# A change to a kernel

A Trainium2 kernel in Tile. Each change is traced through the code before it is run; then its result is given, and at the end why.

## The inputs

From the reference program:

~~~python
kernel_name = 'mk_adj_resnorm_d4_adj_256_1f9602'
~~~

The reference program's inputs, by name, type and shape:

~~~text
x: float32 [4096, 256]
adj: float32 [4096, 4096]
L0_gnn_W: float32 [512, 256]
L0_gnn_b: float32 [256]
L1_gnn_W1: float32 [64, 256]
L1_gnn_W2: float32 [64, 64]
L1_gnn_W3: float32 [64, 256]
L1_gnn_U1: float32 [2, 256, 256]
L1_gnn_U2: float32 [2, 256, 256]
L1_gnn_ln_g: float32 [256]
L1_gnn_ln_b: float32 [256]
L2_gnn_weight: float32 [513, 256]
L2_gnn_bias: float32 [256]
L3_gnn_W: float32 [256, 256]
L3_gnn_b: float32 [256]
~~~

## The kernel

This version passes the check below. Parts that the changes do not touch are left out, as marked.

~~~python
import math
from contextlib import ExitStack, nullcontext
import numpy as np
import concourse.bass as bass
import concourse.tile as tile
from concourse import mybir
from concourse.masks import make_identity
from concourse._compat import with_exitstack
F32 = mybir.dt.float32
I32 = mybir.dt.int32
U8 = mybir.dt.uint8
F32R = mybir.dt.float32r
AF = mybir.ActivationFunctionType
ALU = mybir.AluOpType
AX = mybir.AxisListType
PSUM = bass.MemoryType.PSUM
DRAM = bass.MemoryType.DRAM
P = 128
D = 256
DA = 64
STEPS = 2
TOP_P = 0.9
LN_EPS = 1e-5
UPPER = -4096
BITS_HI = 0x3F800001
ALL_BITS = 30
NG = 16
PROBES = 5
LATER = (1, 4)
KEPT = 16
MATCHES_LATER = 3
MATCHES = 1
PAD = 8 * MATCHES_LATER
AIM = 0.65
TINY = 1e-18
@with_exitstack
def gnn_stack(ctx, tc, x, adjt, adjn, w0, b0, w1, w2t, w3t, u1t, u2t, ln_g, ln_b, w2, b2, w3, b3, out):
    nc = tc.nc
    N = x.shape[0]
    NT = N // P
    LC = min(512, N)
    NLC = N // LC
    JP = min(8, NT)
    NJP = NT // JP
    J0 = min(4, NT)
    BITS_LO = int(np.array(0.09 / N, np.float32).view(np.int32))
    const = ctx.enter_context(tc.tile_pool(name="const", bufs=1))
    xpool = ctx.enter_context(tc.tile_pool(name="xpool", bufs=1))
    hpool = ctx.enter_context(tc.tile_pool(name="hpool", bufs=1))
    work = ctx.enter_context(tc.tile_pool(name="work", bufs=2))
    dram = ctx.enter_context(tc.tile_pool(name="dram", bufs=1, space=DRAM))
    ps_two = ctx.enter_context(tc.tile_pool(name="ps_two", bufs=1, space=PSUM))
    ps_acc = ctx.enter_context(tc.tile_pool(name="ps_acc", bufs=1, space=PSUM))
    ps_tr = ctx.enter_context(tc.tile_pool(name="ps_tr", bufs=2, space=PSUM))
    ps_lg = ctx.enter_context(tc.tile_pool(name="ps_lg", bufs=2, space=PSUM))
    mm_bank = ps_two.tile([P, 2, D], F32, name="mm_bank")
    acc_bank = ps_two.tile([P, 2, D], F32, name="acc_bank")
    turns = {"mm": 0, "acc": 0}
    def half(bank):
        turns[bank] ^= 1
        return (mm_bank if bank == "mm" else acc_bank)[:, turns[bank], :]
    def load_bcast(pool, src, name):
        t = pool.tile([P, src.shape[0]], F32, name=name)
        nc.scalar.dma_start(t, src[None, :].to_broadcast([P, src.shape[0]]))
        return t
    keys = ExitStack()
    kS = keys.enter_context(tc.tile_pool(name="keys", bufs=1)).tile([P, N], F32R, name="kS")
    ident = const.tile([P, P], F32, name="ident")
    make_identity(nc, ident)
    ones_col = const.tile([P, 1], F32, name="ones_col")
    nc.vector.memset(ones_col, 1.0)
    mhalf = const.tile([P, 1], F32, name="mhalf")
    nc.vector.memset(mhalf, -0.5)
    rs = const.tile([P, NT], F32, name="rs")
    dinv = const.tile([P, NT], F32, name="dinv")
    nef = const.tile([P, NT], F32, name="nef")
    wq_sb = const.tile([P, 2, 2 * DA], F32, name="wq_sb")
    w3t_sb = const.tile([P, 2, 2 * DA], F32, name="w3t_sb")
    x1_d = dram.tile([N, D], F32, name="x1_d")
    x1b_d = dram.tile([N, D], F32, name="x1b_d")
    x2_d = dram.tile([N + P, D], F32, name="x2_d")
    x3_d = dram.tile([N, D], F32, name="x3_d")
    xa_d = dram.tile([N + P, D], F32, name="xa_d")
    xf_d = dram.tile([N, D], F32, name="xf_d")
    list_d = [dram.tile([N + P, 1], I32, name=f"list{n}_d") for n in range(STEPS)]
    adj8_d = [dram.tile([P, NT, P], U8, name=f"adj8_{it}_d") for it in range(NT)]
    h_d = dram.tile([N + P, D], F32, name="h_d")
    k_d = dram.tile([N + P, P], F32, name="k_d")
    blank = const.tile([P, NT], I32, name="blank")
    nc.gpsimd.iota(blank, pattern=[[1, NT]], base=0, channel_multiplier=NT)
    nc.vector.tensor_scalar(blank, blank, P - 1, None, op0=ALU.bitwise_and)
    nc.vector.tensor_scalar(blank, blank, float(N), None, op0=ALU.add)
    for t in list_d:
        nc.sync.dma_start(t[:N, :].rearrange("(p k) o -> p (k o)", k=NT), blank)
    def rows(t, it):
        return t[it * P : (it + 1) * P, :]
    def all_rows(t):
        return t.rearrange("(t p) d -> p t d", p=P)
    def load_w(pool, src, name):
        t = pool.tile([P, src.shape[0] // P, src.shape[1]], F32, name=name)
        nc.scalar.dma_start(t, src.rearrange("(c p) o -> p c o", p=P))
        return t
    def adj_piece(pool, src, it, c, tag, jp=JP, bufs=4):
        t = pool.tile([P, jp, P], F32R, tag=tag, name=f"{tag}_{it}_{c}", bufs=bufs)
        nc.gpsimd.dma_start(t, src[it, :, c * jp : (c + 1) * jp, :])
        return t
    def split(up, dst, src):
        nc.vector.tensor_scalar(up, src.bitcast(I32), UPPER, None, op0=ALU.bitwise_and)
        nc.scalar.copy(dst[:, :, :D], up.bitcast(F32))
        nc.vector.tensor_sub(dst[:, :, D:], src, up.bitcast(F32))
    def load_halves(scratch, src, queue):
        xh = hpool.tile([P, NT, 2 * D], F32R, tag="H", name="xh")
        W = J0 * D
        for c in range(NT // J0):
            s = slice(c * J0, (c + 1) * J0)
            t, up = (scratch[:, k * W : (k + 1) * W].rearrange("p (j d) -> p j d", d=D) for k in (c % 2, 2 + c % 2))
            if queue is None:
                t = src[:, s, :]
            else:
                queue.dma_start(t, all_rows(src)[:, s, :])
            split(up.bitcast(I32), xh[:, s, :], t)
        return xh
    def adj_matmul(pool, acc, it, halves, jp, each=None):
        for c in range(NT // jp):
            a = adj_piece(pool, adjt, it, c, "adjt", jp)
            for j in range(jp):
                jt = c * jp + j
                nc.tensor.matmul(acc, a[:, j, :], halves(jt), start=(jt == 0), stop=(jt == NT - 1))
            if each is not None:
                each(c, a)
    def transposed(*srcs):
        n = 2 * len(srcs)
        ps = ps_tr.tile([P, 4, P], F32, tag="tr", name="tr")
        for s, src in enumerate(srcs):
            for c in range(2):
                nc.tensor.transpose(ps[:, 2 * s + c, :], src[:, c * P : (c + 1) * P], ident)
        t = work.tile([P, 4, P], F32, tag="xt", name="xt")
        turns["xt"] = nc.scalar.copy(t[:, :n, :], ps[:, :n, :])
        return t
    def ln_stats(t):
        st = work.tile([P, 6], F32, tag="bn6", name="bn6")
        nc.vector.bn_stats(st, t)
        mv = work.tile([P, 2], F32, tag="bn2", name="bn2")
        nc.vector.bn_aggr(mv, st)
        ve = work.tile([P, 1], F32, tag="ve", name="ve")
        nc.vector.tensor_scalar(ve, mv[:, 1:2], LN_EPS, None, op0=ALU.add)
        r = work.tile([P, 1], F32, tag="rstd", name="rstd")
        nc.gpsimd.tensor_tensor(r, ve, mhalf, op=ALU.pow)
        return mv, r
    def ln_apply(dst, t, stats):
        mv, r = stats
        nc.vector.tensor_scalar(dst, t, mv[:, 0:1], r, op0=ALU.subtract, op1=ALU.mult)
    def upper(ps):
        up = work.tile([P, P], I32, tag="upk", name="upk", bufs=1)
        nc.vector.tensor_scalar(up, ps.bitcast(I32), UPPER, None, op0=ALU.bitwise_and)
        return up.bitcast(F32)
    def make_keys(xt, dst):
        ps = ps_lg.tile([P, 512], F32, tag="lg", name="k_ps")
        for c in range(2):
            nc.tensor.matmul(ps[:, :P], w3t_sb[:, c, :], xt[:, c, :], start=(c == 0), stop=(c == 1))
        up = upper(ps[:, :P])
        nc.scalar.copy(dst[:DA, :], up[:DA, :])
        nc.vector.tensor_sub(dst[DA:, :], ps[DA:, :P], up[DA:, :])
    with tc.tile_pool(name="l0", bufs=1) as l0, tc.tile_pool(name="l0w", bufs=2) as l0w:
        x0h = load_halves(l0.tile([P, 4 * J0 * D], F32, name="scratch"), x, nc.scalar)
        w0_sb = load_w(l0, w0, "w0_sb")
        lb_sb = load_bcast(l0, ln_b, "lb_sb")
        b0_sb = load_bcast(l0, b0, "b0_sb")
        w1_sb = l0.tile([DA, D], F32, name="w1_sb")
        nc.scalar.dma_start(w1_sb, w1)
        w2t_sb = l0.tile([DA, DA], F32, name="w2t_sb")
        nc.scalar.dma_start(w2t_sb, w2t)
        for c in range(2):
            ps = half("mm")
            nc.tensor.matmul(ps[:, :DA], w1_sb[:, c * P : (c + 1) * P], w2t_sb, start=True, stop=True)
            for h in range(2):
                nc.scalar.copy(wq_sb[:, c, h * DA : (h + 1) * DA], ps[:, :DA])
        for h in range(2):
            nc.scalar.dma_start(w3t_sb[:, :, h * DA : (h + 1) * DA], w3t.rearrange("(c p) o -> p c o", p=P))
        x1 = xpool.tile([P, NT, D], F32, tag="X", name="x1")
        deg1 = l0.tile([P, NT], F32, name="deg1")
        def l0_main(it):
            acc = ps_acc.tile([P, 512], F32, tag=("acc", "nef")[it % 2], name="acc")
            W = J0 * P
            sums = l0w.tile([P, W], F32, tag="sums", name="sums")
            pieces = []
            def partial(c, a):
                pieces.append(a)
                a = a.bitcast(F32).rearrange("p j i -> p (j i)")
                for k in range(0, JP * P, W):
                    if c == 0 and k == W:
                        nc.vector.tensor_add(sums, a[:, :W], a[:, W : 2 * W])
                    elif c > 0:
                        nc.vector.tensor_add(sums, sums, a[:, k : k + W])
                if c + 1 == NJP:
                    for k in (W // 2, W // 4):
                        nc.vector.tensor_add(sums[:, :k], sums[:, :k], sums[:, k : 2 * k])
            adj_matmul(l0w, acc, it, lambda jt: x0h[:, jt, :], JP, partial)
            return acc, sums, pieces
        def l0_bytes(it, pieces):
            with tc.issue_after(turns["xt"].ins) if it > 0 else nullcontext():
                for c, a in enumerate(pieces):
                    a8 = l0w.tile([P, JP, P], U8, tag="a8", name="a8")
                    nc.scalar.copy(a8, a.bitcast(F32))
                    nc.sync.dma_start(adj8_d[it][:, c * JP : (c + 1) * JP, :], a8)
        def l0_degrees(it, sums):
            pd = half("acc")
            nc.tensor.matmul(pd[:, 0:1], sums[:, :P], ones_col, start=True, stop=True)
            deg = pd[:, 0:1]
            rd = work.tile([P, 1], F32, tag="rdeg", name="rdeg")
            nc.vector.tensor_scalar(rd, deg, 1.0, None, op0=ALU.max)
            nc.vector.reciprocal(rd, rd)
            d1 = deg1[:, it : it + 1]
            nc.vector.tensor_scalar(d1, deg, 1.0, None, op0=ALU.add)
            nc.vector.reciprocal(rs[:, it : it + 1], d1)
            return rd
        def l0_agg(acc, rd):
            agg = l0w.tile([P, D], F32, tag="agg", name="agg")
            nc.scalar.activation(agg, acc[:, :D], AF.Copy, scale=rd)
            nc.vector.scalar_tensor_tensor(agg, acc[:, D:], rd, agg, op0=ALU.mult, op1=ALU.add)
            return agg
        def l0_end(it, agg):
            xi = l0w.tile([P, D], F32, tag="x0i", name="x0i")
            nc.scalar.dma_start(xi, rows(x, it))
            xt = transposed(xi, agg)
            ps = half("mm")
            for c in range(4):
                nc.tensor.matmul(ps, xt[:, c, :], w0_sb[:, c, :], start=(c == 0), stop=(c == 3))
            t = l0w.tile([P, D], F32, tag="t", name="t")
            nc.vector.tensor_add(t, ps, b0_sb)
            nc.vector.scalar_tensor_tensor(t, t, 0.0, xi, op0=ALU.max, op1=ALU.add)
            ln_apply(x1[:, it, :], t, ln_stats(t))
            x1b = l0w.tile([P, D], F32, tag="x1b", name="x1b")
            nc.vector.tensor_add(x1b, x1[:, it, :], lb_sb)
            nc.sync.dma_start(rows(x1_d, it), x1[:, it, :])
            nc.sync.dma_start(rows(x1b_d, it), x1b)
        def l0_keys(it):
            make_keys(transposed(x1[:, it, :]), kS[:, it * P : (it + 1) * P])
        acc = None
        for it in range(NT + 1):
            if it >= 1:
                agg = l0_agg(acc, l0_degrees(it - 1, sums))
            if it < NT:
                acc, sums, adj_pieces = l0_main(it)
            if it >= 3:
                l0_keys(it - 3)
            if it >= 1:
                l0_end(it - 1, agg)
            if it < NT:
                l0_bytes(it, adj_pieces)
        nc.gpsimd.tensor_tensor(dinv, deg1, mhalf.to_broadcast([P, NT]), op=ALU.pow)
        l0_keys(NT - 2)
        l0_keys(NT - 1)
    with tc.tile_pool(name="l1", bufs=1, reuse_waits="tile") as l1:
        cur = {"late": False, "n": 0, "nef_done": False}
        FIRST = [[range(k * NT // 16, (k + 1) * NT // 16) for k in range(2)]]
        FIRST.append([range(5 * NT // 32, 8 * NT // 32), range(8 * NT // 32, 11 * NT // 32)])
        ones_sq = l1.tile([P, P], F32, name="ones_sq")
        nc.vector.memset(ones_sq, 1.0)
        before = l1.tile([P, P], F32, name="before")
        nc.gpsimd.affine_select(before, ones_sq, pattern=[[1, P]], compare_op=ALU.is_gt, fill=0.0, base=0,
                                channel_multiplier=-1)
        ident_r = l1.tile([P, P], F32R, name="ident_r")
        nc.vector.tensor_copy(ident_r, ident)
        upto = l1.tile([P, PAD], F32, name="upto")
        nc.gpsimd.iota(upto, pattern=[[1, PAD]], base=0, channel_multiplier=0, allow_small_or_imprecise_dtypes=True)
        spare = l1.tile([P, 1], F32, name="spare")
        nc.gpsimd.iota(spare, pattern=[[0, 1]], base=N, channel_multiplier=1, allow_small_or_imprecise_dtypes=True)
        spare0 = l1.tile([P, 1], F32, name="spare0")
        nc.vector.memset(spare0, 0.0)
        ids = l1.tile([P, NT], I32, name="ids")
        nc.gpsimd.iota(ids, pattern=[[P, NT]], base=0, channel_multiplier=1)
        slots_of = [l1.tile([P, NT], I32, name=f"slots{n}") for n in range(STEPS)]
        def load_u(n):
            for name, src in (("u1", u1t), ("u2", u2t)):
                t = l1.tile([P, 2, D], F32, tag=name, name=name)
                nc.scalar.dma_start(t, src[n].rearrange("(c p) o -> p c o", p=P))
                cur[name] = t
        def query(xi, xt=None):
            if xt is None:
                xt = transposed(xi)
            ps = half("mm")
            for c in range(2):
                nc.tensor.matmul(ps[:, :P], wq_sb[:, c, :], xt[:, c, :], start=(c == 0), stop=(c == 1))
            up = upper(ps[:, :P])
            q = [work.tile([P, P], F32R, tag=f"q{k}", name=f"q{k}", bufs=3) for k in range(2)]
            nc.scalar.copy(q[0], up)
            nc.vector.tensor_sub(q[1], ps[:, :P], up)
            return q
        def first_queries(src):
            qs = []
            for i in range(2):
                t = work.tile([P, D], F32, tag="h", name="xq")
                nc.sync.dma_start(t, rows(src, i))
                qs.append(query(t))
            return qs
        def logits_chunk(l, q, c):
            s = slice(c * LC, (c + 1) * LC)
            pl = ps_lg.tile([P, 512], F32, tag="lg", name="lg")
            for k in range(2):
                nc.tensor.matmul(pl[:, :LC], q[k], kS[:, s], start=(k == 0), stop=(k == 1))
            nc.scalar.copy(l[:, s], pl[:, :LC])
        def logits_in(l):
            nc.vector.memset(l[:, N:], -1.0)
            return l
        def small(tag, w=1, dt=F32, bufs=2):
            if cur["late"]:
                return cur["lw"].tile([P, w], dt, tag=tag, name=f"{tag}_l", bufs=2 if w == 1 else 1)
            return work.tile([P, w], dt, tag=tag, name=tag, bufs=bufs)
        GW = max(N // NG, 8)
        ngr = N // GW
        def groups(src, dst, ngr=ngr):
            for g in range(ngr):
                nc.vector.max(dst[:, 8 * g : 8 * g + 8], src[:, g * GW : (g + 1) * GW])
        NQ = 4
        QW = N // NQ
        spare_row = l1.tile([P, 4 * QW], U8, name="spare_row")
        no_e = spare_row[:, 4 * P : 4 * P + QW]
        def sparse(st):
            return cur["n"] == 0 and st["tile"] is not None
# ... lines 321 to 333 left out
        def peak_groups(st):
            st["cand"] = cand = small("cand", 8 * ngr, bufs=1)
            groups(st["e"], cand)
            st["m"] = m = small("m")
            nc.vector.tensor_reduce(m, cand, axis=AX.X, op=ALU.max)
            nc.vector.tensor_scalar(m, m, -1.0, None, op0=ALU.mult)
            st["base"] = None
        def peak(st):
            st["m"] = m = small("m")
            nc.vector.tensor_reduce(m, st["e"][:, :N], axis=AX.X, op=ALU.max)
            nc.vector.tensor_scalar(m, m, -1.0, None, op0=ALU.mult)
# ... lines 345 to 384 left out
        def tops(st, rounds):
            cand = st["cand"]
            W = 8 * rounds
# ... lines 388 to 398 left out
        def pick(st, rounds):
            top, thr, base = st["top"], st["thr"], st["base"]
            W = 8 * rounds
# ... lines 402 to 434 left out
        def whole(st, kept):
            nc.vector.tensor_scalar(kept, kept, 1e-12, None, op0=ALU.max)
            st["sc"] = sc = small("sc")
            nc.vector.reciprocal(sc, kept)
# ... lines 439 to 487 left out
        def settle(st, loop=False):
# ... lines 489 to 495 left out
            M = 8 * (MATCHES if st["base"] is None else MATCHES_LATER)
# ... lines 497 to 512 left out
        def gather(st, k):
            st["G"][k] = g = cur["w"].tile([P, D], F32, tag="G", name="G", bufs=8)
            nc.gpsimd.indirect_dma_start(
                out=g, out_offset=None, in_=x1_d, in_offset=bass.IndirectOffsetOnAxis(ap=st["at"][:, k : k + 1], axis=0))
        GP = LC // P
        def neighbours(n, i, g, acc_r, pn, xf):
            if g % 2 == 0:
                cur["a8"] = cur["w"].tile([P, 2 * GP, P], U8, tag="adj8", name="adj8", bufs=3)
                nc.sync.dma_start(cur["a8"], adj8_d[i][:, g * GP : (g + 2) * GP, :])
            a = cur["w"].tile([P, GP, P], F32R, tag="adjq", name="adjq", bufs=2)
# ... lines 523 to 528 left out
            if pn is not None:
                if g % (NLC // 2) == 0:
                    cur["b8"] = cur["w"].tile([P, NT // 2, P], U8, tag="adjn8", name="adjn8", bufs=2)
                    nc.gpsimd.dma_start(cur["b8"], adjn[i, :, g * GP : g * GP + NT // 2, :])
                b = cur["w"].tile([P, GP, P], F32R, tag="adjn", name="adjn", bufs=2)
# ... lines 534 to 539 left out
        def r_acc(i):
            return ps_acc.tile([P, 512], F32, tag=("acc", "nef")[i % 2 if cur["nef_done"] else 0], name="acc_r", bufs=1)
        def r_end(i, acc_r, pn):
            xf_new = work.tile([P, D], F32, tag="xf_new", name="xf_new", bufs=1)
            nc.scalar.activation(xf_new, acc_r[:, :D], AF.Copy, scale=rs[:, i : i + 1])
            nc.vector.scalar_tensor_tensor(xf_new, acc_r[:, D:], rs[:, i : i + 1], xf_new, op0=ALU.mult, op1=ALU.add)
            if pn is not None:
                junk = spare_row.bitcast(F32)[:, :P]
                nc.vector.scalar_tensor_tensor(junk, pn[:, :P], 1.0, ident, op0=ALU.mult, op1=ALU.mult,
                                               accum_out=nef[:, i : i + 1])
            nc.sync.dma_start(rows(xf_d, i), xf_new)
        def r_product(n, i, xf):
            acc_r, pn = r_acc(i), None
            if n == 0:
                pn = ps_acc.tile([P, 512], F32, tag="nef", name="nef_ps", bufs=1)
            for g in range(NLC):
                neighbours(n, i, g, acc_r, pn, xf)
            r_end(i, acc_r, pn)
        def pieces(n, st, nxt, ops, rs_now=()):
            G = GP
# ... lines 560 to 566 left out
            if with_r:
                i, = rs_now
                acc_r, pn = r_acc(i), None
                if n == 0:
                    pn = ps_acc.tile([P, 512], F32, tag="nef", name="nef_ps", bufs=1)
            ats = {}
            def turn(g):
                ps = ps_tr.tile([P, 4, P], F32, tag="tr", name="at_ps")
                for j in range(G):
                    nc.tensor.transpose(ps[:, j, :], e[:, (g * G + j) * P : (g * G + j + 1) * P], ident)
                at = cur["w"].tile([P, G, P], F32, tag="at", name="at", bufs=2)
                ats[g] = at
                nc.scalar.copy(at[:, :G, :], ps[:, :G, :])
            if st is not None and not few:
                turn(0)
            for g in range(NLC):
                if nxt is not None:
                    logits_chunk(nxt["e"], nxt["q"], g)
                if few:
                    per = KEPT // NLC
                    for k in range(g * per, (g + 1) * per):
                        if k % 4 == 0:
                            dg = cur["w"].tile([P, 4, P], F32, tag="at", name="dg", bufs=2)
# ... lines 590 to 608 left out
            else:
                xa_new = work.tile([P, D], F32, tag="xa_new", name="xa_new", bufs=1)
                nc.scalar.activation(xa_new, acc_a, AF.Copy, scale=st["sc"])
                if n + 1 < STEPS:
                    put(xa_d, st, xa_new)
                st["xa"] = xa_new
            if with_r:
                r_end(i, acc_r, pn)
        def put(dst, st, t):
            if "to" in st:
                nc.gpsimd.indirect_dma_start(
                    out=dst, out_offset=bass.IndirectOffsetOnAxis(ap=st["to"][:, 0:1], axis=0), in_=t, in_offset=None)
            else:
                nc.sync.dma_start(rows(dst, st["tile"]), t)
        def fetch(n, st):
            i = st["tile"]
            for key, src in (("xf", xf_d), ("res", h_d if n else x1_d), ("x1", x1b_d)):
                if n == 0 and (key == "x1" or key == "res" and i is not None):
                    continue
                if i is None:
                    st[key] = gathered(src, st, key)
                else:
                    st[key] = work.tile([P, D], F32, tag=key, name=key, bufs=1)
                    nc.sync.dma_start(st[key], rows(src, i))
            if n == 0 and i is not None:
                st["res"] = cur["xa"][:, i, :]
        def gathered(src, st, tag):
            t = work.tile([P, D], F32, tag=tag, name=tag, bufs=1)
            nc.gpsimd.indirect_dma_start(
                out=t, out_offset=None, in_=src[:N, :], in_offset=bass.IndirectOffsetOnAxis(ap=st["from"][:, 0:1], axis=0))
            return t
        def mix(n, st):
            xt = transposed(st["xf"], st["xa"])
            ps = half("mm")
            for c in range(4):
                u = cur["u1" if c < 2 else "u2"]
                nc.tensor.matmul(ps, xt[:, c, :], u[:, c % 2, :], start=(c == 0), stop=(c == 3))
            h = work.tile([P, D], F32, tag="h", name="h")
            nc.vector.tensor_add(h, ps, st["res"])
            if n + 1 < STEPS:
                put(h_d, st, h)
                ps = half("mm")
                for c in range(2):
                    nc.tensor.matmul(ps[:, :P], xt[:, 2 + c, :], w3t_sb[:, c, :], start=(c == 0), stop=(c == 1))
                up = upper(ps[:, :P])
                kt = work.tile([P, P], F32, tag="kt", name="kt", bufs=1)
                nc.scalar.copy(kt[:, :DA], up[:, :DA])
                nc.vector.tensor_sub(kt[:, DA:], ps[:, DA:P], up[:, DA:])
                put(k_d, st, kt)
            return h
        def after(n, st):
            def s1():
                st["h"] = mix(n, st)
            def s2():
                h = st["h"]
                mv, r = ln_stats(h)
                nc.vector.scalar_tensor_tensor(h, h, mv[:, 0:1], cur["g"], op0=ALU.subtract, op1=ALU.mult)
                nc.vector.scalar_tensor_tensor(h, h, r, st["x1"], op0=ALU.mult, op1=ALU.add)
                ln_apply(h, h, ln_stats(h))
                put(x2_d, st, h)
            return [s1] if n + 1 < STEPS else [s1, s2]
        def take_rows(n, slots, e):
            st = {"tile": None, "e": logits_in(e)}
            st["to"] = to = small("to", 1, I32)
            nc.sync.dma_start(to, list_d[n][slots, :])
            st["from"] = fr = small("from", 1, I32)
            nc.vector.tensor_scalar(fr, to, float(N - 1), None, op0=ALU.min)
            return st, gathered(xa_d if n else x1_d, st, "xf_new")
        def all_logits(st, q):
            for c in range(NLC):
                logits_chunk(st["e"], q, c)
        def put_off(n, k, e, later):
            base = work.tile([P, 1], F32, tag="base", name="base", bufs=2)
            nc.vector.tensor_scalar(base, later["base"], float((k + 1) * P), None, op0=ALU.max)
            later["base"] = base
            st, xg = take_rows(n, slice(k * P, (k + 1) * P), e)
            yield
            q = query(xg)
# ... lines 687 to 703 left out
        def left_over(n, e, later):
            count = work.tile([P, 1], I32, tag="count_l", name="count_l", bufs=1)
            nc.vector.tensor_scalar(count, later["base"], float(P - 1 - LATER[n] * P), 0.0, op0=ALU.add, op1=ALU.max)
            nc.vector.tensor_scalar(count, count, P.bit_length() - 1, None, op0=ALU.arith_shift_right)
            v = nc.values_load(count[0:1, 0:1], min_val=0, max_val=NT - LATER[n])
            with tc.For_i(0, v, 1) as k:
# ... lines 710 to 715 left out
                for _ in settle(st, True):
                    pass
                pieces(n, st, None, {})
                for f in after(n, st):
                    f()
                cur["late"] = False
        def run_step(n, es):
            later = {"base": spare0}
            tiles = {}
            last = []
            jobs = []
            def advance(job):
                cur["late"] = True
                st = next(job["stages"], "end")
                cur["late"] = False
                if st == "end":
                    return True
                if st is not None:
                    job["st"] = st
                return False
            def finish(job, last):
                while not advance(job):
                    pass
                ops = {}
                for k, fs in enumerate(last):
                    ops[k + 1] = fs
                cur["late"] = True
                pieces(n, job["st"], None, ops)
                cur["late"] = False
                return [[f] for f in after(n, job["st"])]
            starts = {min((k + 1) * NT // LATER[n] - 1, NT - 2): k for k in range(LATER[n])}
            for i in range(-2, NT):
                st = tiles.pop(i, None)
                cd = tiles.get(i + 1)
                nxt = None
                if i + 2 < NT:
                    nxt = {"tile": i + 2, "q": cur["qs"].pop(0), "e": logits_in(es[i % 2]), "later": later, "G": {}}
                    tiles[i + 2] = nxt
                if i + 1 == NT:
                    for fs in last:
                        for f in fs:
                            f()
                    last = []
                    left_over(n, es[NT % 2], later)
                ops = {}
                def at(g, f, *args):
                    ops.setdefault(g, []).append(lambda: f(*args))
                for g, fs in zip((1, 2), last):
                    for f in fs:
                        at(g, f)
                if 0 < i + 2 < NT - 1:
                    turned = []
                    g = 1 if n else 6
                    at(g - 1, lambda i, turned: turned.append(transposed(cur["xa"][:, i + 3, :])), i, turned)
                    at(g, lambda turned: cur["qs"].append(query(None, turned[0])), turned)
                if cd is not None:
                    peak_groups(cd)
                    at(1, exp_rows, cd)
                for job in jobs:
                    at(1, advance, job)
                if cd is not None:
                    rounds = 8 if n else KEPT // 8
                    at(2, tops, cd, rounds)
# ... lines 779 to 783 left out
                    else:
                        at(5, lambda cd: [None for _ in settle(cd)], cd)
                for job in jobs:
                    if n and i + 1 == NT:
                        at(4, advance, job)
                    at(6, advance, job)
                if i + 1 == NT and n == 0:
                    cur["next"] = load_halves(es[1 - NT % 2], xf_d, nc.sync)
                if i < 0:
                    now = FIRST[n][i + 2]
                else:
                    now = [i + 2] if FIRST[n][1][-1] < i + 2 < NT else []
                pieces(n, st, nxt, ops, now)
                last = [[f] for f in after(n, st)] if st is not None else []
                if i in starts:
                    k = starts[i]
                    if len(jobs) > (i == NT - 2):
                        last = finish(jobs.pop(0), last)
                    e = es[NT % 2] if k + 1 == LATER[n] else es[2]
                    jobs.append({"stages": put_off(n, k, e, later)})
                    if i < NT - 2:
                        advance(jobs[-1])
            if n == 0:
                for fs in last:
                    for f in fs:
                        f()
                last = []
                cur["late"] = True
                fetch(n, jobs[0]["st"])
                cur["late"] = False
                cur["nef_done"] = True
                for i in range(FIRST[1][0][0]):
                    r_product(1, i, cur["next"])
            for job in jobs:
                last = finish(job, last)
            for fs in last:
                for f in fs:
                    f()
        for n in range(STEPS):
            cur["n"] = n
            with tc.tile_pool(name=f"step{n}", bufs=2, reuse_waits="tile") as cur["w"], \
                    tc.tile_pool(name=f"late{n}", bufs=1, reuse_waits="tile") as cur["lw"]:
                es = [cur["w"].tile([P, N + PAD], F32, tag=f"e{k}", name="e", bufs=1) for k in range(2 + n)]
                if n == 0:
                    cur["xa"] = x1
                    cur["qs"] = [query(x1[:, i, :]) for i in range(2)]
                    cur["xf"] = load_halves(es[1], x1, None)
                else:
                    cur["g"] = load_bcast(cur["lw"], ln_g, "g_sb")
                    cur["qs"] = first_queries(xa_d)
                    k_rows = es[1][:, :N].rearrange("p (t d) -> p t d", d=P)
                    for c in range(NLC):
                        s = slice(c * GP, (c + 1) * GP)
                        nc.sync.dma_start(k_rows[:, s, :], all_rows(k_d[:N, :])[:, s, :])
                        ps = ps_tr.tile([P, 4, P], F32, tag="tr", name="kt_ps")
                        for j in range(GP):
                            nc.tensor.transpose(ps[:, j, :], k_rows[:, c * GP + j, :], ident)
                        k = kS[:, c * LC : (c + 1) * LC].rearrange("p (j d) -> p j d", d=P)
                        (nc.vector.tensor_copy if c % 2 else nc.scalar.copy)(k, ps[:, :GP, :])
                    cur["xf"] = cur.pop("next")
                    cur["xa"] = xa = xpool.tile([P, NT, D], F32, tag="X", name="xa")
                    for c in range(NJP):
                        s = slice(c * JP, (c + 1) * JP)
                        nc.scalar.dma_start(xa[:, s, :], all_rows(xa_d[:N, :])[:, s, :])
                load_u(n)
                run_step(n, es)
    keys.close()
    with tc.tile_pool(name="l23", bufs=1, reuse_waits="tile") as l23:
        w2_sb = load_w(l23, w2[: 2 * D, :], "w2_sb")
        w2e_sb = load_bcast(l23, w2[2 * D, :], "w2e_sb")
        b2_sb = load_bcast(l23, b2, "b2_sb")
        w3_sb = load_w(l23, w3, "w3_sb")
        b3_sb = load_bcast(l23, b3, "b3_sb")
        x2h = load_halves(l23.tile([P, 4 * J0 * D], F32, name="scratch"), x2_d[:N, :], nc.sync)
        yh = [pool.tile([P, NT // 2, 2 * D], F32R, tag="X", name=f"yh{k}") for k, pool in enumerate((xpool, l23))]
        dinv2 = l23.tile([P, NT], F32, name="dinv2")
        nc.vector.tensor_mul(dinv2, dinv, dinv)
        def main(it, halves):
            acc = ps_acc.tile([P, 512], F32, tag=("acc", "nef")[it % 2], name="acc")
            adj_matmul(l23, acc, it, halves, JP)
            return acc
        def l2_end(it, acc):
            nn = l23.tile([P, D], F32, tag="agg", name="agg", bufs=2)
            nc.scalar.copy(nn, acc[:, :D])
            nc.vector.tensor_add(nn, nn, acc[:, D:])
            xi = l23.tile([P, D], F32, tag="res", name="x2i", bufs=2)
            nc.sync.dma_start(xi, rows(x2_d, it))
            xt = transposed(xi, nn)
            ps = half("mm")
            for c in range(4):
                nc.tensor.matmul(ps, xt[:, c, :], w2_sb[:, c, :], start=(c == 0), stop=(c == 3))
            nc.vector.tensor_add(xi, xi, b2_sb)
            t = l23.tile([P, D], F32, tag="t", name="t", bufs=2)
            nc.vector.scalar_tensor_tensor(t, w2e_sb, nef[:, it : it + 1], ps, op0=ALU.mult, op1=ALU.add)
            nc.vector.tensor_add(t, t, xi)
            x3 = l23.tile([P, D], F32, tag="h", name="x3", bufs=2)
            ln_apply(x3, t, ln_stats(t))
            nc.sync.dma_start(rows(x3_d, it), x3)
            y = l23.tile([P, 1, D], F32, tag="y", name="y", bufs=2)
            nc.vector.tensor_scalar(y[:, 0, :], x3, dinv[:, it : it + 1], None, op0=ALU.mult)
            up = l23.tile([P, 1, D], I32, tag="up", name="up", bufs=2)
            split(up, yh[2 * it // NT][:, it % (NT // 2), None, :], y)
        def l3_end(it, acc):
            x3 = l23.tile([P, D], F32, tag="res", name="x3i", bufs=2)
            nc.sync.dma_start(x3, rows(x3_d, it))
            a = l23.tile([P, D], F32, tag="agg", name="agg", bufs=2)
            nc.scalar.activation(a, acc[:, :D], AF.Copy, scale=dinv[:, it : it + 1])
            nc.vector.scalar_tensor_tensor(a, acc[:, D:], dinv[:, it : it + 1], a, op0=ALU.mult, op1=ALU.add)
            nc.vector.scalar_tensor_tensor(a, x3, dinv2[:, it : it + 1], a, op0=ALU.mult, op1=ALU.add)
            xt = transposed(a)
            ps = half("mm")
            for c in range(2):
                nc.tensor.matmul(ps, xt[:, c, :], w3_sb[:, c, :], start=(c == 0), stop=(c == 1))
            t = l23.tile([P, D], F32, tag="t", name="t", bufs=2)
            nc.vector.tensor_add(t, ps, b3_sb)
            nc.vector.scalar_tensor_tensor(t, t, 0.0, x3, op0=ALU.max, op1=ALU.add)
            o = l23.tile([P, D], F32, tag="h", name="o", bufs=2)
            ln_apply(o, t, ln_stats(t))
            nc.sync.dma_start(rows(out, it), o)
        for halves, end in ((lambda jt: x2h[:, jt, :], l2_end), (lambda jt: yh[2 * jt // NT][:, jt % (NT // 2), :], l3_end)):
            acc = None
            for it in range(NT):
                new = main(it, halves)
                if acc is not None:
                    end(it - 1, acc)
                acc = new
            end(NT - 1, acc)
def kernel(x, adj, L0_gnn_W, L0_gnn_b, L1_gnn_W1, L1_gnn_W2, L1_gnn_W3, L1_gnn_U1, L1_gnn_U2,
           L1_gnn_ln_g, L1_gnn_ln_b, L2_gnn_weight, L2_gnn_bias, L3_gnn_W, L3_gnn_b):
    import concourse.bacc as bacc
    from concourse.bass_utils import run_bass_kernel_spmd
    x = np.asarray(x)[::-1]
    adj = np.asarray(adj)[::-1, ::-1]
    n = adj.shape[0]
    blocks = adj.reshape(n // P, P, n // P, P)
    ins = {
        "x": x,
        "adjt": blocks.transpose(0, 3, 2, 1),
        "adjn": blocks.transpose(2, 1, 0, 3),
        "w0": L0_gnn_W,
        "b0": L0_gnn_b,
        "w1": L1_gnn_W1,
        "w2t": np.asarray(L1_gnn_W2).T,
        "w3t": np.asarray(L1_gnn_W3).T,
        "u1t": np.asarray(L1_gnn_U1).transpose(0, 2, 1),
        "u2t": np.asarray(L1_gnn_U2).transpose(0, 2, 1),
        "ln_g": L1_gnn_ln_g,
        "ln_b": L1_gnn_ln_b,
        "w2": L2_gnn_weight,
        "b2": L2_gnn_bias,
        "w3": L3_gnn_W,
        "b3": L3_gnn_b,
    }
    nc = bacc.Bacc("TRN2", target_bir_lowering=False, num_devices=1)
    arrays, args = {}, []
    for name, a in ins.items():
        a = np.ascontiguousarray(a)
        arrays[f"in_{name}"] = a
        args.append(nc.dram_tensor(f"in_{name}", a.shape, mybir.dt.from_np(a.dtype), kind="ExternalInput").ap())
    out = nc.dram_tensor("out", (n, D), F32, kind="ExternalOutput").ap()
    with tile.TileContext(nc) as tc:
        gnn_stack(tc, *args, out)
    r = run_bass_kernel_spmd(nc, [arrays], core_ids=[0])
    return r.results[0]["out"][::-1]
~~~

## The check

Each version is built for the chip and then run in the instruction-level simulator with its race detector on. The run must end, and the outputs must be finite and agree with the reference within bounds. A version can fail by a data race, a semaphore race, a deadlock, NaN or inf, wrong values, a read of memory that it has not written, or a refusal by the build. The simulator fills memory that was never written with NaN and refuses most reads of bytes that still belong to an earlier tile. Tile gives a tile its slot at its first write; tiles of one tag take their slots in the order in which the code first writes them, while other ready work may be reordered; a deadlock over slots is found when the kernel is built. The race detector takes semaphore waits and drains, with what follows from them, as order. Queue order serves between TensorE's matmuls and transposes, except in the row-tile case below; on another engine it does not order a compute instruction's write after an earlier compute instruction's read, whatever the distance. It also counts as data races, when nothing orders them, two engines on one PSUM bank and 32-partition quadrant, reads included; two matmuls from different row tiles of one tiling mode into one bank and quadrant; and two Pool instructions in which different Q7 cores both read or both write the same 16 partitions, the cores being counted from each operand's start partition. A wait on an engine's compute instruction covers its earlier compute instructions. Most reads of SBUF or PSUM bytes last written under another tensor's name are refused, padding included.

## Change 1, to the kernel above

~~~diff
--- before.py
+++ after.py
@@ -80,6 +80,7 @@
     x1b_d = dram.tile([N, D], F32, name="x1b_d")
     x2_d = dram.tile([N + P, D], F32, name="x2_d")
     x3_d = dram.tile([N, D], F32, name="x3_d")
+    zu_d = dram.tile([N + P, 2 * D], F32, name="zu_d")
     xa_d = dram.tile([N + P, D], F32, name="xa_d")
     xf_d = dram.tile([N, D], F32, name="xf_d")
     list_d = [dram.tile([N + P, 1], I32, name=f"list{n}_d") for n in range(STEPS)]
@@ -108,7 +109,7 @@
         nc.vector.tensor_scalar(up, src.bitcast(I32), UPPER, None, op0=ALU.bitwise_and)
         nc.scalar.copy(dst[:, :, :D], up.bitcast(F32))
         nc.vector.tensor_sub(dst[:, :, D:], src, up.bitcast(F32))
-    def load_halves(scratch, src, queue):
+    def load_halves(scratch, src, queue, cols=slice(None)):
         xh = hpool.tile([P, NT, 2 * D], F32R, tag="H", name="xh")
         W = J0 * D
         for c in range(NT // J0):
@@ -117,7 +118,7 @@
             if queue is None:
                 t = src[:, s, :]
             else:
-                queue.dma_start(t, all_rows(src)[:, s, :])
+                queue.dma_start(t, all_rows(src)[:, s, cols])
             split(up.bitcast(I32), xh[:, s, :], t)
         return xh
     def adj_matmul(pool, acc, it, halves, jp, each=None):
@@ -234,6 +235,8 @@
             nc.vector.tensor_add(x1b, x1[:, it, :], lb_sb)
             nc.sync.dma_start(rows(x1_d, it), x1[:, it, :])
             nc.sync.dma_start(rows(x1b_d, it), x1b)
+            if it == NT - 1:
+                nc.sync.dma_start(rows(x2_d, it), x1[:, it, :])
         def l0_keys(it):
             make_keys(transposed(x1[:, it, :]), kS[:, it * P : (it + 1) * P])
         acc = None
@@ -666,7 +669,30 @@
                 nc.vector.scalar_tensor_tensor(h, h, r, st["x1"], op0=ALU.mult, op1=ALU.add)
                 ln_apply(h, h, ln_stats(h))
                 put(x2_d, st, h)
+                if "z" in cur:
+                    put(zu_d, st, zu(h))
             return [s1] if n + 1 < STEPS else [s1, s2]
+        def z_room(e):
+            w = e[:, : 4 * D].rearrange("p (c o) -> p c o", c=2)
+            for k in range(2):
+                nc.sync.dma_start(w[:, :, k * D : (k + 1) * D],
+                                  w2[(1 - k) * D : (2 - k) * D, :].rearrange("(c p) o -> p c o", p=P))
+            cur["z"] = {"w": w, "x": e[:, 4 * D : 8 * D].rearrange("p (k o) -> p k o", o=D),
+                        "out": e[:, 8 * D : 16 * D].rearrange("p (k o) -> p k o", o=2 * D), "n": 0}
+        def zu(x):
+            z = cur["z"]
+            xt = transposed(x)
+            ps = mm_bank.rearrange("p h o -> p (h o)")
+            for c in range(2):
+                nc.tensor.matmul(ps, xt[:, c, :], z["w"][:, c, :], start=(c == 0), stop=(c == 1))
+            out = z["out"][:, z["n"] % 4, :]
+            z["n"] += 1
+            nc.scalar.copy(out, ps)
+            return out
+        def zu_tile(i):
+            x = cur["z"]["x"][:, i % 4, :]
+            nc.sync.dma_start(x, rows(x2_d, i))
+            nc.sync.dma_start(rows(zu_d, i), zu(x))
         def take_rows(n, slots, e):
             st = {"tile": None, "e": logits_in(e)}
             st["to"] = to = small("to", 1, I32)
@@ -733,9 +759,13 @@
                 if st is not None:
                     job["st"] = st
                 return False
-            def finish(job, last):
+            def finish(job, last, todo=()):
                 while not advance(job):
-                    pass
+                    for i in todo[:3]:
+                        zu_tile(i)
+                    todo = todo[3:]
+                for i in todo:
+                    zu_tile(i)
                 ops = {}
                 for k, fs in enumerate(last):
                     ops[k + 1] = fs
@@ -814,8 +844,16 @@
                 cur["nef_done"] = True
                 for i in range(FIRST[1][0][0]):
                     r_product(1, i, cur["next"])
-            for job in jobs:
-                last = finish(job, last)
+            for k, job in enumerate(jobs):
+                todo = []
+                if n > 0 and k + 1 == len(jobs):
+                    for fs in last:
+                        for f in fs:
+                            f()
+                    last = []
+                    z_room(es[1 - NT % 2])
+                    todo = list(range(NT))
+                last = finish(job, last, todo)
             for fs in last:
                 for f in fs:
                     f()
@@ -849,18 +887,24 @@
                 run_step(n, es)
     keys.close()
     with tc.tile_pool(name="l23", bufs=1, reuse_waits="tile") as l23:
-        w2_sb = load_w(l23, w2[: 2 * D, :], "w2_sb")
+        zh = load_halves(l23.tile([P, 4 * J0 * D], F32, name="scratch"), zu_d[:N, :], nc.sync, slice(0, D))
         w2e_sb = load_bcast(l23, w2[2 * D, :], "w2e_sb")
         b2_sb = load_bcast(l23, b2, "b2_sb")
         w3_sb = load_w(l23, w3, "w3_sb")
         b3_sb = load_bcast(l23, b3, "b3_sb")
-        x2h = load_halves(l23.tile([P, 4 * J0 * D], F32, name="scratch"), x2_d[:N, :], nc.sync)
         yh = [pool.tile([P, NT // 2, 2 * D], F32R, tag="X", name=f"yh{k}") for k, pool in enumerate((xpool, l23))]
-        dinv2 = l23.tile([P, NT], F32, name="dinv2")
-        nc.vector.tensor_mul(dinv2, dinv, dinv)
+        def y_halves(jt):
+            return yh[2 * jt // NT][:, jt % (NT // 2), :]
         def main(it, halves):
             acc = ps_acc.tile([P, 512], F32, tag=("acc", "nef")[it % 2], name="acc")
-            adj_matmul(l23, acc, it, halves, JP)
+            for c in range(NJP):
+                a8 = l23.tile([P, JP, P], U8, tag="a8", name="a8", bufs=5)
+                nc.sync.dma_start(a8, adj8_d[it][:, c * JP : (c + 1) * JP, :])
+                a = l23.tile([P, JP, P], F32R, tag="adjt", name="a", bufs=4)
+                nc.scalar.copy(a, a8)
+                for j in range(JP):
+                    jt = c * JP + j
+                    nc.tensor.matmul(acc, a[:, j, :], halves(jt), start=(jt == 0), stop=(jt == NT - 1))
             return acc
         def l2_end(it, acc):
             nn = l23.tile([P, D], F32, tag="agg", name="agg", bufs=2)
@@ -868,46 +912,56 @@
             nc.vector.tensor_add(nn, nn, acc[:, D:])
             xi = l23.tile([P, D], F32, tag="res", name="x2i", bufs=2)
             nc.sync.dma_start(xi, rows(x2_d, it))
-            xt = transposed(xi, nn)
-            ps = half("mm")
-            for c in range(4):
-                nc.tensor.matmul(ps, xt[:, c, :], w2_sb[:, c, :], start=(c == 0), stop=(c == 3))
+            u = l23.tile([P, D], F32, tag="u", name="u", bufs=2)
+            nc.sync.dma_start(u, rows(zu_d, it)[:, D:])
             nc.vector.tensor_add(xi, xi, b2_sb)
+            nc.vector.tensor_add(u, u, xi)
             t = l23.tile([P, D], F32, tag="t", name="t", bufs=2)
-            nc.vector.scalar_tensor_tensor(t, w2e_sb, nef[:, it : it + 1], ps, op0=ALU.mult, op1=ALU.add)
-            nc.vector.tensor_add(t, t, xi)
-            x3 = l23.tile([P, D], F32, tag="h", name="x3", bufs=2)
+            nc.vector.scalar_tensor_tensor(t, w2e_sb, nef[:, it : it + 1], nn, op0=ALU.mult, op1=ALU.add)
+            nc.vector.tensor_add(t, t, u)
+            x3 = l23.tile([P, D], F32, tag="h", name="x3", bufs=3)
             ln_apply(x3, t, ln_stats(t))
             nc.sync.dma_start(rows(x3_d, it), x3)
+            return x3
+        def l2_y(it, x3):
+            xt = transposed(x3)
+            ps = half("mm")
+            for c in range(2):
+                nc.tensor.matmul(ps, xt[:, c, :], w3_sb[:, c, :], start=(c == 0), stop=(c == 1))
             y = l23.tile([P, 1, D], F32, tag="y", name="y", bufs=2)
-            nc.vector.tensor_scalar(y[:, 0, :], x3, dinv[:, it : it + 1], None, op0=ALU.mult)
+            nc.scalar.activation(y[:, 0, :], ps, AF.Copy, scale=dinv[:, it : it + 1])
             up = l23.tile([P, 1, D], I32, tag="up", name="up", bufs=2)
-            split(up, yh[2 * it // NT][:, it % (NT // 2), None, :], y)
+            split(up, y_halves(it)[:, None, :], y)
         def l3_end(it, acc):
             x3 = l23.tile([P, D], F32, tag="res", name="x3i", bufs=2)
             nc.sync.dma_start(x3, rows(x3_d, it))
             a = l23.tile([P, D], F32, tag="agg", name="agg", bufs=2)
-            nc.scalar.activation(a, acc[:, :D], AF.Copy, scale=dinv[:, it : it + 1])
-            nc.vector.scalar_tensor_tensor(a, acc[:, D:], dinv[:, it : it + 1], a, op0=ALU.mult, op1=ALU.add)
-            nc.vector.scalar_tensor_tensor(a, x3, dinv2[:, it : it + 1], a, op0=ALU.mult, op1=ALU.add)
-            xt = transposed(a)
-            ps = half("mm")
-            for c in range(2):
-                nc.tensor.matmul(ps, xt[:, c, :], w3_sb[:, c, :], start=(c == 0), stop=(c == 1))
-            t = l23.tile([P, D], F32, tag="t", name="t", bufs=2)
-            nc.vector.tensor_add(t, ps, b3_sb)
-            nc.vector.scalar_tensor_tensor(t, t, 0.0, x3, op0=ALU.max, op1=ALU.add)
-            o = l23.tile([P, D], F32, tag="h", name="o", bufs=2)
-            ln_apply(o, t, ln_stats(t))
+            d = dinv[:, it : it + 1]
+            nc.scalar.activation(a, acc[:, :D], AF.Copy, scale=d)
+            own = y_halves(it).bitcast(F32)
+            for part in (own[:, :D], own[:, D:], acc[:, D:]):
+                nc.vector.scalar_tensor_tensor(a, part, d, a, op0=ALU.mult, op1=ALU.add)
+            nc.vector.tensor_add(a, a, b3_sb)
+            nc.vector.scalar_tensor_tensor(a, a, 0.0, x3, op0=ALU.max, op1=ALU.add)
+            o = l23.tile([P, D], F32, tag="h", name="o", bufs=3)
+            ln_apply(o, a, ln_stats(a))
             nc.sync.dma_start(rows(out, it), o)
-        for halves, end in ((lambda jt: x2h[:, jt, :], l2_end), (lambda jt: yh[2 * jt // NT][:, jt % (NT // 2), :], l3_end)):
-            acc = None
-            for it in range(NT):
-                new = main(it, halves)
-                if acc is not None:
-                    end(it - 1, acc)
-                acc = new
-            end(NT - 1, acc)
+        done = []
+        for it in range(NT):
+            acc = main(it, lambda jt: zh[:, jt, :])
+            if it > 1:
+                l2_y(it - 2, done.pop(0))
+            if it > 0:
+                done.append(l2_end(it - 1, last))
+            last = acc
+        l2_y(NT - 2, done.pop(0))
+        l2_y(NT - 1, l2_end(NT - 1, last))
+        for it in range(NT):
+            acc = main(it, y_halves)
+            if it > 0:
+                l3_end(it - 1, last)
+            last = acc
+        l3_end(NT - 1, last)
 def kernel(x, adj, L0_gnn_W, L0_gnn_b, L1_gnn_W1, L1_gnn_W2, L1_gnn_W3, L1_gnn_U1, L1_gnn_U2,
            L1_gnn_ln_g, L1_gnn_ln_b, L2_gnn_weight, L2_gnn_bias, L3_gnn_W, L3_gnn_b):
     import concourse.bacc as bacc
~~~

### Trace

1. The hunks, in order.
 - `zu_d` is a new DRAM tile, [N + P, 512].
 - `load_halves` gains `cols`.
 - `l0_end` also writes rows NT-1 of `x2_d` from x1.
 - `after.s2` gains a `zu` put. `z_room`, `zu` and `zu_tile` are new; they use an `es` buffer, the whole of `mm_bank`, and tags `tr` and `xt`.
 - `finish` takes `todo`. The end of `run_step` flushes `last` and calls `z_room` before the last job.
 - In l23, `w2_sb`, `x2h` and `dinv2` go. `zh`, `a8` (5 bufs) and `u` (2) come, and `h` has 3 bufs.
 - `main` reads `adj8_d`. `l2_end` is split with `l2_y`, `l3_end` is rewritten, and the loops are reshaped.

2. Sizes. `at(6, advance, job)` needs chunk 6 to exist, and `KEPT // NLC` must not be zero. NLC = 8, N = 4096, NT = 32, LC = 512, JP = 8, NJP = 4, J0 = 4 fits all printed lines. An `es` tile then has 4120 columns. `z_room` takes columns 0..1023 (w, 2 x 512), 1024..2047 (x, 4 x 256) and 2048..4095 (out, 4 x 512). The end, 4096, lies inside 4120.

3. Is `es[1 - NT % 2]` = es[1] free when `z_room` writes it? Tiles use `es[i % 2]` for tile i + 2, so tile 31 (i = 29) sits in es[1] and is consumed by `pieces` at i = 31. In step 1 `starts` gives i = 7, 15, 23, 30. At i = 15 and 23 the earlier job is finished. At i = 30, `len(jobs) > 1` is false, so two jobs remain. The third job (k = 2) uses es[2] and the last (k = 3) uses es[0]; `left_over` uses es[0] at i = 31, before the last job's first `advance`. Nobody else needs es[1]. Tile tracks the DMA write after the transposes' reads, since both go through that same tile.

4. Are all rows of `x2_d` written before `zu_tile` reads them? Tiles 0..30 put theirs through `last`. At the end, `finish(jobs[0], last)` passes tile 31's functions as ops 1 and 2. The returned functions of job 0 are flushed before `z_room`. `left_over` runs its `after` calls at i = 31, earlier still. Even were tile 31 not put by then, the new layer-0 write gives rows 31 finite bytes. The body of `pieces` is partly left out. Every row is written under the name `x2_d`, so no unwritten read follows.

5. Could stale rows survive in `zu_d`? Only the last job's rows are not final when `zu_tile` runs. `finish` issues all remaining `todo` tiles before `pieces` of that job. The job's s2 runs afterwards with `"z" in cur` true, and `put(zu_d, st, zu(h))` scatters the corrected 512-wide rows through `st["to"]`. The scatter comes later in the code than all 32 row writes, and Tile orders overlapping writes to one DRAM tile. Spare slots point at N..N+127, inside `zu_d`. Their values come from row N-1 through `from`, so they are finite. Earlier jobs and `left_over` ran with "z" absent, but their rows reached `x2_d` before the reads.

6. `zu` on the PE: `transposed(x)` writes two of four blocks and copies `[:n]` with n = 2. The matmuls have K = 128, M = 128, N = 512: exactly one bank, which the Trainium skill's PSUM page gives as the limit. The first has start and clears the whole bank. Could that break an open group in a half of `mm_bank`? `query`, `mix` and the l2 code each complete their group before another is issued, and PE matmuls run in program order. The copy-out by ScalarE and later half writes overlap the rearranged view, so Tile orders them. It closes.

7. Rotation: `x` and `out` use i % 4 and n % 4. At call 4, slot 0 is rewritten after the transpose or the DMA that read it; both hazards are within one tile. `xt` and `tr` have two slots each; `zu` allocates and consumes them in sequence, holding none over a job stage. No cycle of slots forms. The number of stages is partly left out, but the loop after `while` empties `todo` in any case.

8. Algebra of layer 2. With k = 0, w's first half is `w2[D:2D]`; k = 1 gives `w2[0:D]`. So columns 0..255 of `zu_d` are x2 W_agg and 256..511 x2 W_self. The old product was xi with `w2_sb` chunks 0, 1 and nn with 2, 3. Aggregating z equals aggregating x first. `t` = w2e·nef + nn + u + xi + b2, the same sum. `load_halves` reads `[:, s, 0:256]` into a [P, 4, 256] scratch, so shapes match.

9. Adjacency bytes: `l0_bytes` wrote `adj8_d[it][:, c*JP:(c+1)*JP, :]` from the `adjt` pieces at the same indices, for all it and c. `main` reads the same layout, and ScalarE turns U8 into F32R in SBUF. Both matmul operands are F32R. Under a wide range of integer bytes the copy is exact.

10. Layer 3: `l2_y` computes y = dinv·(x3 W3), split into two halves. Then a = dinv·(acc low + own halves + acc high). The old self term dinv²·x3 W3 equals dinv·y, which matches. Bias, relu, the x3 residual and the norm follow as before. `own` is SBUF and `acc[:, D:]` is one PSUM input beside SBUF `a`: legal.

11. Loop by hand: it = 0 only main. it = 1: `l2_end(0)`, done = [x3_0]. it = 2: `l2_y(0)`, then `l2_end(1)`. it = 31: `l2_y(29)`, `l2_end(30)`. After it: `l2_y(30)`, then `l2_y(31, l2_end(31))`. All 32 y tiles are written before layer 3. x3 lives across one further `l2_end`, within 3 slots. main(it) reuses the acc tag of it-2, whose `l2_end` was issued in iteration it-1; no deadlock.

12. Space in l23, bytes: scratch 16384, w2e/b2/b3 3072, w3 2048, yh1 32768, adjt 16384, a8 5120, agg/res/u/t/y/up 12288, h 3072: 91136. Const 3136, X 32768, H 65536. Printed work tags come to about 16.4 thousand. Together about 209,000 against 212,992 (about 208 KiB by the Trainium skill's SBUF page). The remaining work tags are in left-out lines, so the total cannot be formed. A comparison helps: printed step 1 needs keys 16384, es 49440, adj8/adjq/at 11264, l1 10272, g 1024, cand and four scalars 768, which is 89152 plus hidden late tiles. So l23 exceeds the printed part of a phase that already fits by 1984, and the hidden late tiles narrow that. It probably fits.

13. Weighing: no ordering or value fault was found. The riskiest new access is the `zu_tile` read of `x2_d` with a later correction, closed by `todo` being emptied ahead of `pieces` and by the scatter in s2. The main remaining doubt is the SBUF total in l23, where unseen work tags have about 4 KB. A pass is forecast.

Verdict before the run: it passes the check (chance of passing: 82 in 100).

### Result

The version passed the check. It also gave the right result on a Trainium2 chip.

## Why change 1 passed

A near version produced NaN or inf:

~~~text
NonfiniteError: x2_d_103 has 3328 nan elements, 10.15625%
~~~

From that version to this one:

~~~diff
--- before.py
+++ after.py
@@ -236,4 +236,6 @@
             nc.sync.dma_start(rows(x1_d, it), x1[:, it, :])
             nc.sync.dma_start(rows(x1b_d, it), x1b)
+            if it == NT - 1:
+                nc.sync.dma_start(rows(x2_d, it), x1[:, it, :])
         def l0_keys(it):
             make_keys(transposed(x1[:, it, :]), kS[:, it * P : (it + 1) * P])
~~~

The place most likely to break is the read in `zu_tile`: `nc.sync.dma_start(x, rows(x2_d, i))` takes all 128 rows of every tile before the last job has put its corrected rows. The line that keeps it defined is `nc.sync.dma_start(rows(x2_d, it), x1[:, it, :])` under `if it == NT - 1`, in layer 0.

The near version lacks only those two lines. Its message gives 3328 NaN elements, 10.15625%, so the block has 32768 elements: 128 rows of 256, with 13 whole rows unwritten. The message names neither the instruction nor the tile. Likely they are rows of tile 31 deferred to the last job: `put` scatters when `"to" in st`, and such rows would go to spare slots. The lines that would set `"to"` for tile 31 are left out. A dense put of tile 31 after `left_over` could undo that loop's rows, which makes a scatter plausible.

The layer-0 rows are finite stand-ins. Their `zu` result is overwritten when the last job runs `put(zu_d, st, zu(h))`, after every `zu_tile`; its `x2_d` rows are replaced too. The rule, from the check, is that unwritten memory holds NaN.

The trace in hindsight. The forecast was right. Step 4 decided it: "the new layer-0 write gives rows 31 finite bytes". It treated that line as a fallback behind the puts in `last`; the near run shows those puts alone leave 13 rows unwritten. Step 13 then credited only the emptied `todo` and the scatter in `s2`.

Step 11 is false in "x3 lives across one further `l2_end`": `l2_y(it - 2, done.pop(0))` stands before the next `l2_end`, so it crosses none.

Step 12's printed sums recount (91136, 89152, difference 1984), but its fit rested on unseen tags; the pass settles that, and the unseen stage count of step 7.

To carry over. When a change reads whole row tiles of a DRAM buffer before its last scatter, check that every row has a finite earlier write, and that results from stand-in rows are overwritten afterwards.
